# A change to a kernel

A Trainium2 kernel in raw Bass for eight cores. Each change is traced through the code before it is run; then its result is given, and at the end why.

## The inputs

From the reference program:

~~~python
kernel_name = 'mk_recurrent_d1_jaxref_r8_1c3831'
~~~

The reference program's inputs, by name, type and shape, before any split over the cores:

~~~text
L0_attn_x: float32 [32, 256, 128]
L0_attn_rel_pos: float32 [16, 256]
L0_attn_in_proj_w: float32 [384, 128]
L0_attn_in_proj_b: float32 [384]
L0_attn_out_w: float32 [128, 128]
L0_attn_out_b: float32 [128]
L0_attn_w1: float32 [512, 128]
L0_attn_b1: float32 [512]
L0_attn_w2: float32 [128, 512]
L0_attn_b2: float32 [128]
L0_attn_ln1_g: float32 [128]
L0_attn_ln1_b: float32 [128]
L0_attn_ln2_g: float32 [128]
L0_attn_ln2_b: float32 [128]
L0_ffn_W_r: float32 [128, 128]
L0_ffn_W_k: float32 [128, 128]
L0_ffn_W_v: float32 [128, 128]
L0_ffn_mu_r: float32 [128]
L0_ffn_mu_k: float32 [128]
~~~

## The kernel

This version passes the check below. Parts that the changes do not touch are left out, as marked.

~~~python
from contextlib import ExitStack
import numpy as np
import concourse.bass as bass
from concourse import mybir
CORES = 8
ALL_BATCHES, SEQ, EMB, HEADS = 32, 256, 128, 16
BATCHES = ALL_BATCHES // CORES
PAIRS = BATCHES // 2
LAST, LATE = BATCHES - 1, BATCHES - 2
HEAD_DIM = EMB // HEADS
TILE = 128
TT = SEQ // TILE
HIDDEN = 4 * EMB
FT = HIDDEN // TILE
EPS = 1e-5
BOTH_SCALE, BOTH_OFFSET = 1 + EPS, EPS * EPS
MASKED = -1e30
QSCALE = HEAD_DIM ** -0.5
HALF = HEADS // 2
GROUP = 4
ROWS = 32
GROUPS = HEADS // GROUP
ALL_GROUPS = BATCHES * GROUPS
SCORES = TILE + SEQ
UNITS = 3
SQUARE = 32
TURN_LAG = 1
VALUE_LAG = 2
CHAIN = 5
THIRD_BY_VECTOR = (1, 4, 8, 11, 12)
HELD = 4
WARM_PRODUCTS = 11
HOLD_PRODUCTS = 4
C_ID = 0
C_WQ = C_ID + EMB
C_WK_ATT = C_WQ + EMB
C_BQ = C_WK_ATT + EMB
C_BK = C_BQ + 1
# ... lines 39 to 42 left out
C_MR = C_L2 + 1
C_MK = C_MR + 1
C_BV = C_MK + 1
C_B1 = C_BV + 1
C_MASK = C_B1 + FT
C_MIX = C_MASK + GROUPS
C_WV_ATT = C_MIX
C_WR = C_WV_ATT + EMB
C_WK = C_WR + EMB
C_WV = C_WK + EMB
C_MLP = C_WV + EMB
C_WO = C_MLP
C_W1 = C_WO + EMB
C_W2 = C_W1 + HIDDEN
C_BO = C_W2 + HIDDEN
C_B2 = C_BO + EMB
C_ALL = C_B2 + EMB
F32 = mybir.dt.float32
BF16 = mybir.dt.bfloat16
ALU = mybir.AluOpType
ACT = mybir.ActivationFunctionType
def group_heads(grp):
    return [grp // 2 * HALF + 2 * j + grp % 2 for j in range(GROUP)]
def first_step(b):
    return (b + 1) * GROUPS - 1 + VALUE_LAG
def gated_block(nc, x, consts, rel_qk, out):
    with ExitStack() as ctx:
        def sb(name, shape, dt=F32):
            return ctx.enter_context(nc.sbuf_tensor(name, shape, dt))
        def sem(name):
            return ctx.enter_context(nc.semaphore(name))
# ... lines 74 to 103 left out
        prob = sb("prob", [128, HELD, UNITS, 512])
        heads = sb("heads", [128, 2, SEQ // SQUARE, 2, 2, HEAD_DIM])
        rsum = sb("rsum", [128, 2, SEQ // SQUARE, 2])
        on = sb("on", [128, SEQ // SQUARE, 2, 2, HEAD_DIM])
        bo = sb("bo", [128, EMB])
        onT = sb("onT", [128, SEQ])
# ... lines 110 to 122 left out
        bank = {name: ctx.enter_context(nc.psum_tensor(name, [128, 512], F32))
                for name in ("psS0", "psS1", "psS2", "psS3", "psB0", "psB1", "psP", "psQ")}
        s_x = [sem(f"s_xin{b}") for b in range(BATCHES)]
        s_cqk, s_cmix, s_cmlp = sem("s_cqk"), sem("s_cmix"), sem("s_cmlp")
# ... lines 127 to 141 left out
        s_again2, s_again3 = sem("s_again2"), sem("s_again3")
        s_pv, s_heads, s_rsum, s_on = sem("s_pv"), sem("s_heads"), sem("s_rsum"), sem("s_on")
        s_onT, s_attps, s_bvps, s_bo = sem("s_onT"), sem("s_attps"), sem("s_bvps"), sem("s_bo")
        s_xb, s_x1, s_st2, s_mv2 = sem("s_xb"), sem("s_x1"), sem("s_st2"), sem("s_mv2")
        s_var2, s_ln2, s_mean2 = sem("s_var2"), sem("s_ln2"), sem("s_mean2")
        s_xh2, s_x1b = sem("s_xh2"), sem("s_x1b")
        s_x2Tps, s_xmT, s_upps = sem("s_x2Tps"), sem("s_xmT"), sem("s_upps")
        s_h, s_hv = sem("s_h"), sem("s_hv")
        s_dnps, s_gy, s_gated, s_base = sem("s_dnps"), sem("s_gy"), sem("s_gated"), sem("s_base")
        s_halves = sem("s_halves")
        s_yo = [sem(f"s_yo{b}") for b in range(BATCHES)]
        s_out = [sem(f"s_out{b}") for b in range(BATCHES)]
        def col(c):
            return cst[:, c:c + 1]
        def spread(c):
            return cst[:, c:c + EMB].unsqueeze(1).to_broadcast([128, TT, EMB])
        def thirds(g):
            by_vector = sum(done <= g for done in THIRD_BY_VECTOR)
            return (s_again2, by_vector) if g in THIRD_BY_VECTOR else (s_less2, g + 1 - by_vector)
        def fourths(g):
            return (s_again3, 1) if g == ALL_GROUPS - 1 else (s_less3, g + 1)
        def chains(s):
            return [(b, s - first_step(b)) for b in range(BATCHES) if -2 <= s - first_step(b) <= CHAIN]
        XH_BANK = ["psB0", "psQ", "psP", "psP"]
        XN0_BANK = ["psP", "psQ", "psP", "psP"]
        QK_BANK = [None, "psQ", "psB1", "psB1"]
        V_BANK = ["psP", "psP"]
        MIX_K_BANK = ["psP", "psP"]
        MIX_R_BANK = ["psQ", "psB1"]
        MIX_Y_BANK = ["psQ", "psB1"]
        BIAS_BANK = "psQ"
        ATTEND_BANK = ["psP", "psQ", "psQ", "psS0"]
        MIDDLE_BANK = ["psP", "psP", "psP", "psS3"]
        UP_BANK = [("psP", "psQ"), ("psP", "psQ"), ("psS1", "psS2")]
        DOWN_BANK = ["psP", "psP", "psP"]
        LAST_UP_BANK = ["psS0", "psS1", "psS2", "psB1"]
        LAST_DOWN_BANK = ["psB0", "psQ"]
        def q_source(b):
            return bank["psQ" if b == 0 else QK_BANK[b]][:, 0:SEQ]
        def k_source(b):
            return bank["psB1"][:, 0:SEQ] if b == 0 else bank[QK_BANK[b]][:, SEQ:2 * SEQ]
        block = ctx.enter_context(nc.Block())
        @block.sync
        def _(sp):
            xv = x.rearrange("b (t p) e -> b p t e", p=TILE)
            ov = out.rearrange("b (t p) e -> b p t e", p=TILE)
            def load_x(b):
                sp.dma_start(xin[:, b], xv[b]).then_inc(s_x[b], 16)
            def load_rel(grp):
                rows = slice(grp * GROUP, (grp + 1) * GROUP)
                sp.dma_start(relA[:, rows], rel_qk[:, rows]).then_inc(s_relA[grp], 16)
            def store_out(b):
                sp.wait_ge(s_yo[b], 1)
                sp.dma_start(ov[b], yo[:, b % 2]).then_inc(s_out[b], 16)
            def store_half(b, t):
                sp.wait_ge(s_halves, t + 1)
                sp.dma_start(ov[b, :, t], yo[:, b % 2, t]).then_inc(s_out[b], 16)
            load_x(0)
            sp.dma_start(cst[:, 0:C_MIX], consts[:, 0:C_MIX]).then_inc(s_cqk, 16)
            load_x(1)
# ... lines 202 to 207 left out
            sp.dma_start(cst[:, C_MLP:C_ALL], consts[:, C_MLP:C_ALL]).then_inc(s_cmlp, 16)
            for b in range(LAST):
                store_out(b)
            for t in range(TT):
                store_half(LAST, t)
            for b in range(BATCHES):
                sp.wait_ge(s_out[b], 16 * TT if b == LAST else 16)
        @block.gpsimd
        def _(pool):
            def power(b0, b1, n):
                pool.wait_ge(s_lna, n)
                nc.gpsimd.tensor_tensor(rstd[:, :, b0:b1], lna[:, :, b0:b1], neghalf[:, :, b0:b1],
                                        ALU.pow).then_inc(s_rstd, 1)
            def norm0(b):
                pool.wait_ge(s_rstd, min(b + 2, 4))
                pool.wait_ge(s_negmean, min(b + 1, 3))
                for t in range(TT):
                    ins = nc.gpsimd.tensor_scalar(xn0[:, b, t], xin[:, b, t], negmean[:, b, t:t + 1],
                                                  rstd[:, 0, b, t:t + 1], ALU.add, ALU.mult)
                ins.then_inc(s_xn0[b], 1)
            def keys_apart(b):
                first = 0 if b else 1
                pool.wait_ge(s_kT, b + 1)
                shape = [128, GROUPS - first, SEQ]
                nc.gpsimd.tensor_tensor(kM[:, b, first:GROUPS], kT[:, b].unsqueeze(1).to_broadcast(shape),
                                        cst[:, C_MASK + first:C_MASK + GROUPS].unsqueeze(2).to_broadcast(shape),
                                        ALU.mult).then_inc(s_km, 1)
            def differences(p):
                pool.wait_ge(s_xn0T, 2 * p + 2)
                if p:
                    pool.wait_ge(s_xk, p)
                    pool.wait_ge(s_xr, p)
                both = slice(2 * p, 2 * p + 2)
                nc.gpsimd.tensor_tensor(dx[:], xn0T[:, both, 1:SEQ + 1], xn0T[:, both, 0:SEQ],
                                        ALU.subtract).then_inc(s_dx, 1)
            def square(p):
                pool.wait_ge(s_krelu, p + 1)
                nc.gpsimd.tensor_tensor(krelu[:], krelu[:], krelu[:], ALU.mult).then_inc(s_kact, 1)
            def less_max(g):
                pool.wait_ge(s_max, GROUP * g + 2)
                for t, keys in enumerate((slice(0, TILE), slice(TILE, SCORES))):
                    rows = score[:, g % 2, 0:2, keys]
                    top = negmax[:, GROUP * g:GROUP * g + 2, t].unsqueeze(2).to_broadcast(list(rows.shape))
                    ins = nc.gpsimd.tensor_tensor(rows, top, rows, ALU.subtract)
                ins.then_inc(s_less01, 1)
            def residual(b):
                pool.wait_ge(s_bo, 1)
                pool.wait_ge(s_xn0[b], 1)
                if b:
                    pool.wait_ge(s_x1, TT * b)
                bias = bo[:].unsqueeze(1).to_broadcast([128, TT, EMB])
                nc.gpsimd.tensor_tensor(xb[:], xn0[:, b], bias, ALU.add).then_inc(s_xb, 1)
            def power2(b):
                pool.wait_ge(s_var2, b + 1)
                nc.gpsimd.tensor_tensor(lnb[:, 1], lnb[:, 0], neghalf[:, 0, 0], ALU.pow).then_inc(s_ln2, 1)
            def norm2(b):
                nc.gpsimd.tensor_scalar(lnb[:, 2], mv2[:, :, 0], -1.0, 1.0, ALU.mult, ALU.mult).then_inc(s_mean2, 1)
                pool.wait_ge(s_ln2, b + 1)
                pool.wait_ge(s_mean2, b + 1)
                if b:
                    pool.wait_ge(s_x2Tps, b)
                for t in range(TT):
                    ins = nc.gpsimd.tensor_scalar(xh2[:, t], x1[:, b % 2, t], lnb[:, 2, t:t + 1],
                                                  lnb[:, 1, t:t + 1], ALU.add, ALU.mult)
                ins.then_inc(s_xh2, 1)
            def without_down(b):
                pool.wait_ge(s_cmlp, 16)
                pool.wait_ge(s_x1, TT * (b + 1))
                nc.gpsimd.tensor_tensor(x1b[:], x1[:, b % 2], spread(C_B2), ALU.add).then_inc(s_x1b, 1)
                pool.wait_ge(s_x1b, b + 1)
                pool.wait_ge(s_gate, b // 2 + 1)
                nc.gpsimd.tensor_tensor(gated[:], x1b[:], gate[:, b].rearrange("p (t e) -> p t e", t=TT),
                                        ALU.mult).then_inc(s_gated, 1)
                pool.wait_ge(s_gated, b + 1)
                nc.gpsimd.tensor_tensor(base[:, b % 2], gated[:], xin[:, b], ALU.add).then_inc(s_base, 1)
            def finish(b):
                pool.wait_ge(s_gy, b + 1)
                pool.wait_ge(s_base, b + 1)
                if b >= 2:
                    pool.wait_ge(s_out[b - 2], 16)
                nc.gpsimd.tensor_tensor(yo[:, b % 2], gy[:], base[:, b % 2], ALU.add).then_inc(s_yo[b], 1)
# ... lines 289 to 299 left out
            power(1, 2, 2)
            norm0(1)
            pool.wait_ge(s_cqk, 16)
            keys_apart(0)
            for s in range(ALL_GROUPS):
                if s in (7, 11):
                    power2(s // GROUPS - 1)
                    norm2(s // GROUPS - 1)
                less_max(s)
                if s == 0:
                    power(2, BATCHES, 3)
                if s == 1:
                    norm0(2)
                    norm0(3)
                if s == 2:
                    differences(0)
                    keys_apart(1)
                if s == 5:
                    square(0)
                if s == 6:
                    keys_apart(2)
                if s == 7:
                    differences(1)
                if s == 8:
                    without_down(0)
                if s == 10:
                    keys_apart(3)
                if s == 11:
                    square(1)
                if s == 12:
                    without_down(1)
                    finish(0)
                if s == 14:
                    power2(LATE)
                    norm2(LATE)
                if s == 15:
                    finish(1)
                if s in (5, 9, 13):
                    residual(s // GROUPS - 1)
            residual(LAST)
            without_down(LATE)
            power2(LAST)
            pool.wait_ge(s_xh2, BATCHES)
            without_down(LAST)
            finish(LATE)
        @block.scalar
        def _(act):
            def turned(b):
                act.wait_ge(s_xhps, b + 1)
                if b:
                    act.wait_ge(s_xn0ps, b + 1)
                nc.scalar.activation(xn1T[:, b], bank[XH_BANK[b]][:, 0:SEQ], ACT.Identity, scale=col(C_G1),
                                     bias=col(C_L1)).then_inc(s_xn1T, 1)
            def turned0(b):
                act.wait_ge(s_fill, 2)
                act.wait_ge(s_xn0ps, b + 1)
                nc.scalar.activation(xn0T[:, b, 1:SEQ + 1], bank[XN0_BANK[b]][:, SEQ:2 * SEQ],
                                     ACT.Copy).then_inc(s_xn0T, 1)
            def queries(b):
                act.wait_ge(s_qps, b + 1)
                if b:
                    act.wait_ge(s_kaps, b + 1)
                nc.scalar.activation(qT[:, b], q_source(b), ACT.Identity, scale=QSCALE, bias=bqs[:]).then_inc(s_q, 1)
            def keys(b):
                nc.scalar.activation(kT[:, b], k_source(b), ACT.Identity, bias=col(C_BK)).then_inc(s_kT, 1)
            def values(p):
                act.wait_ge(s_vps, p + 1)
                dst = vst[:, 2 * p:2 * p + 2].rearrange("p s t h w -> p (s t h w)")
                dst = bass.AP(dst.tensor, dst.offset,
                              [list(dst.ap[0]), [64, 2 * TT * HEADS // 2], [32 + HEAD_DIM, 2], [1, HEAD_DIM]])
                nc.scalar.activation(dst, bank[V_BANK[p]][:].rearrange("p (m g w) -> p m g w", g=2, w=HEAD_DIM),
                                     ACT.Copy).then_inc(s_v, 1)
            def relu_k(p):
                act.wait_ge(s_kps, p + 1)
                if p:
                    act.wait_ge(s_yps, p)
                nc.scalar.activation(krelu[:], bank[MIX_K_BANK[p]][:], ACT.Relu, scale=0.5).then_inc(s_krelu, 1)
            def tanh_r(p):
                act.wait_ge(s_rps, p + 1)
                nc.scalar.activation(thr[:, p], bank[MIX_R_BANK[p]][:], ACT.Tanh, scale=0.5).then_inc(s_thr, 1)
            def tanh_y(p):
                act.wait_ge(s_y2, p + 1)
                if p:
                    act.wait_ge(s_gate, p)
                nc.scalar.activation(thy[:], thr[:, p], ACT.Tanh).then_inc(s_thy, 1)
            def less_max(g, j, done):
                n = GROUP * g + j
                act.wait_ge(s_max, n + 1)
                for t, keys in enumerate((slice(0, TILE), slice(TILE, SCORES))):
                    rows = score[:, g % 2, j, keys]
                    ins = nc.scalar.activation(rows, rows, ACT.Identity, scale=-1.0, bias=negmax[:, n, t:t + 1])
                ins.then_inc(done, 1)
            def exponentiate(g, i):
                act.wait_ge(s_turned, UNITS * g + i + 1)
                if g >= HELD:
                    act.wait_ge(s_pv, g // 2 - 1)
                nc.scalar.activation(prob[:, g % HELD, i], bank[f"psB{i % 2}"][:], ACT.Exp).then_inc(s_prob, 1)
            def take_middle(b):
                act.wait_ge(s_x2Tps, b + 1)
                if b:
                    act.wait_ge(s_upps, 2 * b)
                nc.scalar.activation(xmT[:], bank[MIDDLE_BANK[b]][:, 0:SEQ], ACT.Identity, scale=col(C_G2),
                                     bias=col(C_L2)).then_inc(s_xmT, 1)
            def hidden(b, i):
                act.wait_ge(s_upps, 2 * b + i + 1)
                if b:
                    act.wait_ge(s_dnps, b)
                ps = bank[UP_BANK[b][i]]
                for j in range(2):
                    k = 2 * i + j
                    ins = nc.scalar.activation(hT[:, k], ps[:, j * SEQ:(j + 1) * SEQ], ACT.Relu, bias=col(C_B1 + k))
                ins.then_inc(s_h, 1)
# ... lines 412 to 418 left out
            act.wait_ge(s_first, 1)
            keys(0)
            for s in range(ALL_GROUPS):
                g = s - TURN_LAG
                if s == 0:
                    turned0(0)
                    turned(1)
                    turned0(1)
                if s == 2:
                    queries(1)
                    keys(1)
                if s == 4:
                    turned(3)
                    turned0(3)
                if s == 5:
                    tanh_r(0)
                if s == 6:
                    queries(2)
                    keys(2)
                if s == 8:
                    take_middle(0)
                if s == 9:
                    hidden(0, 1)
                if s == 10:
                    queries(3)
                    keys(3)
                if s == 12:
                    tanh_r(1)
                    take_middle(1)
                if s == 13:
                    hidden(1, 1)
                if g >= 0:
                    exponentiate(g, 0)
                    if s == 6:
                        values(1)
                    if s == 10:
                        relu_k(1)
                    exponentiate(g, 1)
                if s == 8:
                    tanh_y(0)
                if s == 14:
                    tanh_y(1)
                if s not in THIRD_BY_VECTOR:
                    less_max(s, 2, s_less2)
                if s == 1:
                    act.wait_ge(s_fill, 5)
                    values(0)
                if s == 2:
                    turned(2)
                    turned0(2)
                if s == 4:
                    relu_k(0)
                if s == 8:
                    hidden(0, 0)
                if s == 12:
                    hidden(1, 0)
                if g >= 0 and s % 2 == 0:
                    exponentiate(g, 2)
                if s < ALL_GROUPS - 1:
                    less_max(s, 3, s_less3)
                if s % 2 == 1:
                    exponentiate(g, 2)
            take_middle(LATE)
            for i in range(UNITS):
                exponentiate(ALL_GROUPS - 1, i)
            hidden(LATE, 0)
            hidden(LATE, 1)
            take_middle(LAST)
            for k in range(0, FT, 2):
                act.wait_ge(s_upps, 2 * LAST + k + 1)
                if k == 0:
                    act.wait_ge(s_dnps, LAST)
                nc.scalar.activation(hT[:, k], bank[LAST_UP_BANK[k]][:, 0:SEQ], ACT.Relu,
                                     bias=col(C_B1 + k)).then_inc(s_h, 1)
        @block.vector
        def _(dve):
            def token_stats(b):
                dve.wait_ge(s_x[b], 16)
                for t in range(TT):
                    ins = nc.vector.bn_stats(stats[:, b, t], xin[:, b, t])
                ins.then_inc(s_stats, 1)
            def token_means(b):
                dve.wait_ge(s_stats, b + 1)
                for t in range(TT):
                    ins = nc.vector.bn_aggr(mv[:, b, t], stats[:, b, t])
                ins.then_inc(s_mv, 1)
            def norm_args(b0, b1):
                dve.wait_ge(s_mv, b1)
                v = mv[:, b0:b1, :, 1]
                nc.vector.tensor_scalar(lna[:, 1, b0:b1], v, BOTH_SCALE, BOTH_OFFSET, ALU.mult, ALU.add)
                nc.vector.tensor_scalar(lna[:, 0, b0:b1], v, EPS, None, ALU.add).then_inc(s_lna, 1)
                nc.vector.tensor_scalar(negmean[:, b0:b1], mv[:, b0:b1, :, 0], -1.0, None,
                                        ALU.mult).then_inc(s_negmean, 1)
            def norm1(b):
                if b >= 2:
                    dve.wait_ge(s_xhps, b - 1)
                for t in range(TT):
                    ins = nc.vector.tensor_scalar(xh[:, b % 2, t], xin[:, b, t], mv[:, b, t, 0:1],
                                                  rstd[:, 1, b, t:t + 1], ALU.subtract, ALU.mult)
                ins.then_inc(s_xh, 1)
            def first_keys(g0, g1):
                dve.wait_ge(s_kaps, 1)
                shape = [128, g1 - g0, SEQ]
                nc.vector.scalar_tensor_tensor(out=kM[:, 0, g0:g1], in0=k_source(0).unsqueeze(1).to_broadcast(shape),
                                               scalar=col(C_BK),
                                               in1=cst[:, C_MASK + g0:C_MASK + g1].unsqueeze(2).to_broadcast(shape),
                                               op0=ALU.add, op1=ALU.mult).then_inc(s_first, 1)
            def mix(p, dst, c, done, used):
                both = slice(2 * p, 2 * p + 2)
                dve.wait_ge(s_dx, p + 1)
                if p:
                    dve.wait_ge(used, p)
                nc.vector.scalar_tensor_tensor(out=dst[:], in0=dx[:], scalar=col(c), in1=xn0T[:, both, 0:SEQ],
                                               op0=ALU.mult, op1=ALU.add).then_inc(done, 1)
            def product(p):
                dve.wait_ge(s_yps, p + 1)
                dve.wait_ge(s_thr, p + 1)
                nc.vector.scalar_tensor_tensor(out=thr[:, p], in0=thr[:, p], scalar=1.0, in1=bank[MIX_Y_BANK[p]][:],
                                               op0=ALU.add, op1=ALU.mult).then_inc(s_y2, 1)
            def gates(p):
                dve.wait_ge(s_thy, p + 1)
                nc.vector.scalar_tensor_tensor(out=gate[:, 2 * p:2 * p + 2].rearrange("p b n -> p (b n)"), in0=thy[:],
                                               scalar=1.0, in1=thr[:, p], op0=ALU.add, op1=ALU.mult).then_inc(s_gate, 1)
            def row_max(n):
                g, j = n // GROUP, n % GROUP
                if g < GROUPS and j == 0:
                    dve.wait_ge(s_relA[g], 16)
                if g >= 2:
                    dve.wait_ge(s_turned, UNITS * (g - 1))
                dve.wait_ge(s_sps, n + 1)
                for t, keys in enumerate((slice(0, TILE), slice(TILE, SCORES))):
                    ins = nc.vector.tensor_tensor_reduce(
                        out=score[:, g % 2, j, keys], in0=bank[f"psS{j}"][:, keys],
                        in1=relA[:, n % HEADS, SEQ - (t + 1) * TILE:SEQ], scale=-1.0, scalar=-MASKED,
                        op0=ALU.add, op1=ALU.min, accum_out=negmax[:, n, t:t + 1])
                ins.then_inc(s_max, 1)
            def less_max(g, j, done):
                n = GROUP * g + j
                dve.wait_ge(s_max, n + 1)
                for t, keys in enumerate((slice(0, TILE), slice(TILE, SCORES))):
                    ins = nc.vector.scalar_tensor_tensor(
                        out=score[:, g % 2, j, keys], in0=bank[f"psS{j}"][:, keys], scalar=negmax[:, n, t:t + 1],
                        in1=relA[:, n % HEADS, SEQ - (t + 1) * TILE:SEQ], op0=ALU.add, op1=ALU.add)
                ins.then_inc(done, 1)
            def turn_heads(b, u):
                dve.wait_ge(s_pv, 2 * b + u + 1)
                nc.vector.transpose(heads[:, u].rearrange("p n i g w -> p (n i g w)"),
                                    bank["psQ"][:, 0:SEQ]).then_inc(s_heads, 1)
            def normalise(b, u):
                dve.wait_ge(s_heads, 2 * b + u + 1)
                nc.vector.reciprocal(rsum[:, u], heads[:, u, :, 1, :, 0]).then_inc(s_rsum, 1)
                dve.wait_ge(s_rsum, 2 * b + u + 1)
                nc.vector.tensor_tensor(
                    on[:, :, u], heads[:, u, :, 0],
                    rsum[:, u].unsqueeze(3).to_broadcast([128, SEQ // SQUARE, 2, HEAD_DIM]), ALU.mult).then_inc(s_on, 1)
            def turn_back(b):
                dve.wait_ge(s_on, 2 * b + 2)
                if b:
                    dve.wait_ge(s_attps, b)
                nc.vector.transpose(onT[:], on[:].rearrange("p n u g w -> p (n u g w)")).then_inc(s_onT, 1)
            def add_biases():
                dve.wait_ge(s_bvps, 1)
                nc.vector.tensor_tensor(bo[:], bank[BIAS_BANK][:, 0:EMB], cst[:, C_BO:C_BO + EMB],
                                        ALU.add).then_inc(s_bo, 1)
            def middle_stats(b):
                dve.wait_ge(s_attps, b + 1)
                dve.wait_ge(s_xb, b + 1)
                if b >= 2:
                    dve.wait_ge(s_x1b, b - 1)
                for t in range(TT):
                    nc.vector.tensor_tensor(x1[:, b % 2, t], bank[ATTEND_BANK[b]][:, t * EMB:(t + 1) * EMB],
                                            xb[:, t], ALU.add).then_inc(s_x1, 1)
                for t in range(TT):
                    dve.wait_ge(s_x1, TT * b + t + 1)
                    nc.vector.bn_stats(stats2[:, t], x1[:, b % 2, t]).then_inc(s_st2, 1)
                if b:
                    dve.wait_ge(s_xh2, b)
                for t in range(TT):
                    dve.wait_ge(s_st2, TT * b + t + 1)
                    ins = nc.vector.bn_aggr(mv2[:, t], stats2[:, t])
                ins.then_inc(s_mv2, 1)
                dve.wait_ge(s_mv2, b + 1)
                nc.vector.tensor_scalar(lnb[:, 0], mv2[:, :, 1], EPS, None, ALU.add).then_inc(s_var2, 1)
            def norm2(b):
                dve.wait_ge(s_ln2, b + 1)
                dve.wait_ge(s_x2Tps, b)
                for t in range(TT):
                    ins = nc.vector.tensor_scalar(xh2[:, t], x1[:, b % 2, t], mv2[:, t, 0:1], lnb[:, 1, t:t + 1],
                                                  ALU.subtract, ALU.mult)
                ins.then_inc(s_xh2, 1)
            def relu(k, ps):
                return nc.vector.tensor_scalar(hT[:, k], ps, col(C_B1 + k), 0.0, ALU.add, ALU.max)
            def gate_down(b):
                dve.wait_ge(s_dnps, b + 1)
                dve.wait_ge(s_gate, b // 2 + 1)
                if b:
                    dve.wait_ge(s_yo[b - 1], 1)
                ps = bank[DOWN_BANK[b]]
                nc.vector.tensor_tensor(gy[:], ps[:, 0:SEQ].rearrange("p (t e) -> p t e", t=TT),
                                        gate[:, b].rearrange("p (t e) -> p t e", t=TT), ALU.mult).then_inc(s_gy, 1)
            nc.vector.memset(idle[:], 0.0).then_inc(s_idle, 1)
            nc.vector.memset(vst[:, 0], 0.0).then_inc(s_vfill, 1)
            token_stats(0)
            token_means(0)
            norm_args(0, 1)
            dve.wait_ge(s_rstd, 1)
            norm1(0)
            dve.wait_ge(s_cqk, 16)
            nc.vector.tensor_scalar(bqs[:], col(C_BQ), QSCALE, None, ALU.mult).then_inc(s_bq, 1)
            token_stats(1)
            token_means(1)
            norm_args(1, 2)
            dve.wait_ge(s_rstd, 2)
            for t in range(TT):
                ins = nc.vector.tensor_scalar(xn0[:, 0, t], xin[:, 0, t], mv[:, 0, t, 0:1], rstd[:, 0, 0, t:t + 1],
                                              ALU.subtract, ALU.mult)
            ins.then_inc(s_xn0[0], 1)
            first_keys(0, 1)
            dve.wait_ge(s_rstd, 3)
            norm1(1)
            for s in range(ALL_GROUPS):
                for j in range(GROUP):
                    row_max(s * GROUP + j)
                if s in THIRD_BY_VECTOR:
                    less_max(s, 2, s_again2)
                if s == ALL_GROUPS - 1:
                    less_max(s, 3, s_again3)
                for b, at in chains(s):
                    if at == -2:
                        turn_heads(b, 0)
                        normalise(b, 0)
                    if at == 0:
                        turn_heads(b, 1)
                        normalise(b, 1)
                        turn_back(b)
                    if at == 1:
                        middle_stats(b)
                if s == 10:
                    gate_down(0)
                if s == 13:
                    gate_down(1)
                if s == 0:
                    for b in range(2, BATCHES):
                        token_stats(b)
                    for b in range(2, BATCHES):
                        token_means(b)
                    norm_args(2, BATCHES)
                if s == 1:
                    dve.wait_ge(s_rstd, 4)
                    norm1(2)
                if s == 2:
                    add_biases()
                    norm1(3)
                if s == 3:
                    mix(0, xkT, C_MK, s_xk, s_kps)
                    mix(0, xrT, C_MR, s_xr, s_rps)
                if s == 6:
                    product(0)
                if s == 8:
                    gates(0)
                    mix(1, xkT, C_MK, s_xk, s_kps)
                if s == 9:
                    mix(1, xrT, C_MR, s_xr, s_rps)
                if s == 12:
                    product(1)
                if s == 15:
                    gates(1)
            turn_heads(LAST, 1)
            normalise(LAST, 1)
            turn_back(LAST)
            middle_stats(LAST)
            norm2(LAST)
            gate_down(LATE)
            for k in range(1, FT, 2):
                dve.wait_ge(s_upps, 2 * LAST + k + 1)
                if k == 1:
                    dve.wait_ge(s_dnps, LAST)
                relu(k, bank[LAST_UP_BANK[k]][:, 0:SEQ]).then_inc(s_hv, 1)
            dve.wait_ge(s_yo[LATE], 1)
            dve.wait_ge(s_out[LAST - 2], 16)
            dve.wait_ge(s_base, BATCHES)
            for t in range(TT):
                dve.wait_ge(s_dnps, LAST + t + 1)
                nc.vector.tensor_tensor(gy[:, t], bank[LAST_DOWN_BANK[t]][:, 0:EMB],
                                        gate[:, LAST, t * EMB:(t + 1) * EMB], ALU.mult).then_inc(s_gy, 1)
            for t in range(TT):
                dve.wait_ge(s_gy, LAST + t + 1)
                nc.vector.tensor_tensor(yo[:, LAST % 2, t], gy[:, t], base[:, LAST % 2, t],
                                        ALU.add).then_inc(s_halves, 1)
        @block.tensor
        def _(pe):
            released = {}
            def claim(name, *by):
                for done, value in released.get(name, ()):
                    pe.wait_ge(done, value)
                released[name] = by
                return bank[name]
            def turn(dst, src):
                return nc.tensor.transpose(dst, src, ident)
            def weights(c, n=EMB):
                return cst[:, c:c + n]
            def keep_warm(n):
                for _ in range(n):
                    nc.tensor.matmul(bank["psS3"][:], idle[:, 0:128], idle[:], start=True, stop=True)
            def turn_normed(b):
                if b:
                    ps = claim(XH_BANK[b], (s_xn1T, b + 1), (s_xn0T, b + 1))
                else:
                    ps = claim(XH_BANK[b], (s_xn1T, b + 1))
                pe.wait_ge(s_xh, b + 1)
                for t in range(TT):
                    ins = turn(ps[:, t * TILE:(t + 1) * TILE], xh[:, b % 2, t])
                ins.then_inc(s_xhps, 1)
            def turn_normed0(b):
                ps = bank[XN0_BANK[b]] if b else claim(XN0_BANK[b], (s_xn0T, 1))
                pe.wait_ge(s_xn0[b], 1)
                for t in range(TT):
                    ins = turn(ps[:, SEQ + t * TILE:SEQ + (t + 1) * TILE], xn0[:, b, t])
                ins.then_inc(s_xn0ps, 1)
            def project_qk(b):
                if b == 0:
                    claim("psQ", (s_q, 1))
                    claim("psB1", (s_first, 1), (s_kT, 1))
                else:
                    claim(QK_BANK[b], (s_q, b + 1), (s_kT, b + 1))
                pe.wait_ge(s_xn1T, b + 1)
                nc.tensor.matmul(q_source(b), weights(C_WQ), xn1T[:, b], start=True, stop=True).then_inc(s_qps, 1)
                nc.tensor.matmul(k_source(b), weights(C_WK_ATT), xn1T[:, b], start=True, stop=True).then_inc(s_kaps, 1)
            def project_v(p):
                ps = claim(V_BANK[p], (s_v, p + 1))
                pe.wait_ge(s_cmix, 16)
                pe.wait_ge(s_xn1T, 2 * p + 2)
                for n in range(2 * TT):
                    b, t = 2 * p + n // TT, n % TT
                    ins = nc.tensor.matmul(ps[:, n * EMB:(n + 1) * EMB], xn1T[:, b, t * TILE:(t + 1) * TILE],
                                           weights(C_WV_ATT), start=True, stop=True)
                ins.then_inc(s_vps, 1)
            def mix_k(p):
                ps = claim(MIX_K_BANK[p], (s_krelu, p + 1))
                pe.wait_ge(s_xk, p + 1)
                nc.tensor.matmul(ps[:], weights(C_WK), xkT[:], start=True, stop=True).then_inc(s_kps, 1)
            def mix_r(p):
                ps = claim(MIX_R_BANK[p], (s_thr, p + 1))
                pe.wait_ge(s_xr, p + 1)
                for n in range(2 * TT):
                    ins = nc.tensor.matmul(ps[:, n * EMB:(n + 1) * EMB],
                                           xrT[:, n // TT, n % TT * TILE:(n % TT + 1) * TILE], weights(C_WR),
                                           start=True, stop=True)
                ins.then_inc(s_rps, 1)
            def mix_y(p):
                ps = claim(MIX_Y_BANK[p], (s_y2, p + 1))
                pe.wait_ge(s_kact, p + 1)
                for n in range(2 * TT):
                    ins = nc.tensor.matmul(ps[:, n * EMB:(n + 1) * EMB], krelu[:, n * TILE:(n + 1) * TILE],
                                           weights(C_WV), start=True, stop=True)
                ins.then_inc(s_yps, 1)
            def scores(g):
                b, grp = g // GROUPS, g % GROUPS
                if b and grp == 0:
                    pe.wait_ge(s_q, b + 1)
                    pe.wait_ge(s_km, b + 1)
# ... lines 780 to 784 left out
                for j in range(GROUP):
                    rows = slice(ROWS * j, ROWS * (j + 1))
                    if j == 2 and g in THIRD_BY_VECTOR:
                        ps = claim("psS2", thirds(g))
                    elif j == 3 and g == ALL_GROUPS - 1:
                        ps = claim("psS3", fourths(g))
                    else:
                        ps = claim(f"psS{j}", (s_max, GROUP * g + j + 1))
                    nc.tensor.matmul(ps[:, 0:TILE], qT[rows, b, 0:TILE], kM[rows, b, grp, 0:TILE], start=True, stop=True)
                for j in range(GROUP):
                    rows = slice(ROWS * j, ROWS * (j + 1))
                    nc.tensor.matmul(bank[f"psS{j}"][:, TILE:SCORES], qT[rows, b, TILE:SEQ], kM[rows, b, grp, :],
                                     start=True, stop=True).then_inc(s_sps, 1)
            def turn_scores(g, i):
                ps = claim(f"psB{i % 2}", (s_prob, UNITS * g + i + 1))
                if i == 0:
                    pe.wait_ge(s_less01, g + 1)
                if i == 1:
                    for done, value in (thirds(g), fourths(g)):
                        pe.wait_ge(done, value)
                for n in range(GROUP):
                    if i == 2:
                        rows = score[:, g % 2, n, SEQ:SCORES]
                    else:
                        rows = score[:, g % 2, 2 * i + n // 2, n % 2 * TILE:(n % 2 + 1) * TILE]
                    ins = turn(ps[:, n * TILE:(n + 1) * TILE], rows)
                ins.then_inc(s_turned, 1)
            def weigh_values(p):
                b, u = p // 2, p % 2
                ps = claim("psQ", (s_heads, p + 1))
                if u == 0:
                    pe.wait_ge(s_v, b // 2 + 1)
                for gg in range(2):
                    g = 2 * p + gg
                    pe.wait_ge(s_prob, UNITS * (g + 1))
                    for kt in range(TT):
                        for j in range(GROUP):
                            w = vst[:, b, kt, group_heads(g % GROUPS)[j], :]
                            if kt == 0:
                                o = ps[ROWS * j:ROWS * (j + 1), 0:SEQ]
                                pr = prob[:, g % HELD, j // 2, (j % 2) * SEQ:(j % 2 + 1) * SEQ]
                            else:
                                o = ps[ROWS * j:ROWS * (j + 1), TILE:SEQ]
                                pr = prob[:, g % HELD, 2, j * TILE:(j + 1) * TILE]
                            ins = nc.tensor.matmul(o, w, pr, start=(gg == 0 and kt == 0),
                                                   stop=(gg == 1 and kt == 1), skip_group_check=True)
                ins.then_inc(s_pv, 1)
            def weigh_bias():
                ps = claim(BIAS_BANK, (s_bo, 1))
                pe.wait_ge(s_cmlp, 16)
                nc.tensor.matmul(ps[:, 0:EMB], col(C_BV).to_broadcast([128, TILE]), weights(C_WO), start=True,
                                 stop=True).then_inc(s_bvps, 1)
            def attend(b):
                ps = claim(ATTEND_BANK[b], (s_x1, TT * (b + 1)))
                pe.wait_ge(s_onT, b + 1)
                pe.wait_ge(s_cmlp, 16)
                for t in range(TT):
                    ins = nc.tensor.matmul(ps[:, t * EMB:(t + 1) * EMB], onT[:, t * TILE:(t + 1) * TILE],
                                           weights(C_WO), start=True, stop=True)
                ins.then_inc(s_attps, 1)
            def turn_middle(b):
                ps = claim(MIDDLE_BANK[b], (s_xmT, b + 1))
                pe.wait_ge(s_xh2, b + 1)
                for t in range(TT):
                    ins = turn(ps[:, t * TILE:(t + 1) * TILE], xh2[:, t])
                ins.then_inc(s_x2Tps, 1)
            def up(b, i):
                ps = claim(UP_BANK[b][i], (s_h, 2 * b + i + 1))
                pe.wait_ge(s_xmT, b + 1)
                for j in range(2):
                    ins = nc.tensor.matmul(ps[:, j * SEQ:(j + 1) * SEQ], weights(C_W1 + (2 * i + j) * TILE), xmT[:],
                                           start=True, stop=True)
                ins.then_inc(s_upps, 1)
            def down_half(b, t):
                ps = claim(DOWN_BANK[b], (s_gy, b + 1)) if t == 0 else bank[DOWN_BANK[b]]
                for k in range(FT):
                    if k % 2 == 0:
                        pe.wait_ge(s_h, 2 * b + k // 2 + 1)
                    ins = nc.tensor.matmul(ps[:, t * EMB:(t + 1) * EMB], hT[:, k, t * TILE:(t + 1) * TILE],
                                           weights(C_W2 + k * EMB), start=(k == 0), stop=(k == FT - 1))
                if t == TT - 1:
                    ins.then_inc(s_dnps, 1)
            def last_up(k):
                ps = claim(LAST_UP_BANK[k])
                pe.wait_ge(s_xmT, BATCHES)
                nc.tensor.matmul(ps[:, 0:SEQ], weights(C_W1 + k * TILE), xmT[:], start=True,
                                 stop=True).then_inc(s_upps, 1)
            def last_down(k):
                done = k // 2 + 1
                if k % 2 == 0:
                    pe.wait_ge(s_h, 2 * LAST + done)
                else:
                    pe.wait_ge(s_hv, done)
                for t in range(TT):
                    ins = nc.tensor.matmul(bank[LAST_DOWN_BANK[t]][:, 0:EMB], hT[:, k, t * TILE:(t + 1) * TILE],
                                           weights(C_W2 + k * EMB), start=(k == 0), stop=(k == FT - 1))
                    if k == FT - 1:
                        ins.then_inc(s_dnps, 1)
# ... lines 883 to 887 left out
            for s in range(ALL_GROUPS):
                scores(s)
                if s >= TURN_LAG:
                    turn_scores(s - TURN_LAG, 0)
                    turn_scores(s - TURN_LAG, 1)
                if s % 2 == 1 and s >= 3:
                    weigh_values((s - 3) // 2)
                    turn_scores(s - TURN_LAG, 2)
# ... lines 896 to 912 left out
                if s in (8, 12):
                    up(s // GROUPS - 2, 0)
                if s == 9:
                    mix_k(1)
                if s == 1 or s % 2 == 0 and s:
                    turn_scores(s - TURN_LAG, 2)
                if s == 1:
                    project_qk(1)
                if s == 2:
                    weigh_bias()
                if s == 4:
                    mix_r(0)
                if s == 5:
                    project_qk(2)
                if s == 6:
                    mix_y(0)
                if s in (8, 12):
                    up(s // GROUPS - 2, 1)
                if s == 9:
                    project_qk(3)
                if s == 10:
                    down_half(0, 0)
                    down_half(0, 1)
                if s == 13:
                    down_half(1, 0)
                    down_half(1, 1)
                if s == 11:
                    mix_r(1)
                if s == 12:
                    mix_y(1)
            g = ALL_GROUPS - 1
            turn_scores(g, 0)
            turn_scores(g, 1)
            up(LATE, 0)
            turn_scores(g, 2)
            weigh_values(2 * LAST + 1)
            up(LATE, 1)
            attend(LAST)
            down_half(LATE, 0)
            down_half(LATE, 1)
            keep_warm(HOLD_PRODUCTS)
            turn_middle(LAST)
            for name in LAST_DOWN_BANK:
                claim(name)
            last_up(0)
            last_up(1)
            for k in range(FT):
                if k + 2 < FT:
                    last_up(k + 2)
                last_down(k)
def kernel(**inputs):
    import concourse.bacc as _bacc
    from concourse.bass_utils import run_bass_kernel_spmd as _run
    a = {k: np.asarray(v) for k, v in inputs.items()}
    def t(w):
        return np.ascontiguousarray(w.T)
    def row(v):
        return np.tile(v[None, :], (128, 1))
    def column(v):
        return v[:, None]
    by_tile = np.array([group_heads(grp) for grp in range(GROUPS)])
    order = (by_tile.T[:, :, None] * HEAD_DIM + np.arange(HEAD_DIM)).reshape(-1)
    mask = (np.arange(EMB)[:, None] // HEAD_DIM % GROUPS == np.arange(GROUPS)[None, :]).astype(np.float32)
    w_q, w_k, w_v = a["L0_attn_in_proj_w"].reshape(3, EMB, EMB)
    b_q, b_k, b_v = a["L0_attn_in_proj_b"].reshape(3, EMB)
    turned = np.arange(EMB).reshape(2, GROUP, 2, HEAD_DIM).transpose(1, 0, 2, 3).reshape(-1)
    w2 = t(a["L0_attn_w2"]).reshape(FT, TILE, EMB).transpose(1, 0, 2).reshape(TILE, HIDDEN)
    consts = np.ascontiguousarray(np.concatenate([
# ... lines 981 to 992 left out
    args = [nc.dram_tensor("in_x", (BATCHES, SEQ, EMB), F32, kind="ExternalInput").ap()]
    args += [nc.dram_tensor(name, v.shape, F32, kind="ExternalInput").ap() for name, v in shared.items()]
    args.append(nc.dram_tensor("out_0", (BATCHES, SEQ, EMB), F32, kind="ExternalOutput").ap())
# ... lines 996 to 1000 left out
~~~

## The check

Each version is built for the chip and then run in the instruction-level simulator with its race detector on. The run must end, and the outputs must be finite and agree with the reference within bounds. A version can fail by a data race, a semaphore race, a deadlock, NaN or inf, wrong values, a read of memory that it has not written, or a refusal by the build. The simulator fills memory that was never written with NaN and refuses most reads of bytes that still belong to an earlier tile.

## Change 1, to the kernel above

~~~diff
--- before.py
+++ after.py
@@ -167,12 +167,12 @@
         QK_BANK = [None, "psQ", "psB1", "psB1"]
         V_BANK = ["psP", "psP"]
         MIX_K_BANK = ["psP", "psP"]
-        MIX_R_BANK = ["psQ", "psB1"]
+        MIX_R_BANK = ["psB1", "psB1"]
         MIX_Y_BANK = ["psQ", "psB1"]
         BIAS_BANK = "psQ"
         ATTEND_BANK = ["psP", "psQ", "psQ", "psS0"]
         MIDDLE_BANK = ["psP", "psP", "psP", "psS3"]
-        UP_BANK = [("psP", "psQ"), ("psP", "psQ"), ("psS1", "psS2")]
+        UP_BANK = [("psP", "psB1"), ("psP", "psB1"), ("psS1", "psS2")]
         DOWN_BANK = ["psP", "psP", "psP"]
         LAST_UP_BANK = ["psS0", "psS1", "psS2", "psB1"]
         LAST_DOWN_BANK = ["psB0", "psQ"]
@@ -323,9 +323,8 @@
                 if s == 8:
                     without_down(0)
                 if s == 10:
+                    square(1)
                     keys_apart(3)
-                if s == 11:
-                    square(1)
                 if s == 12:
                     without_down(1)
                     finish(0)
@@ -442,8 +441,9 @@
                 if s == 10:
                     queries(3)
                     keys(3)
+                if s == 11:
+                    tanh_r(1)
                 if s == 12:
-                    tanh_r(1)
                     take_middle(1)
                 if s == 13:
                     hidden(1, 1)
@@ -560,6 +560,17 @@
                         out=score[:, g % 2, j, keys], in0=bank[f"psS{j}"][:, keys], scalar=negmax[:, n, t:t + 1],
                         in1=relA[:, n % HEADS, SEQ - (t + 1) * TILE:SEQ], op0=ALU.add, op1=ALU.add)
                 ins.then_inc(done, 1)
+            def normalise_both(b):
+                dve.wait_ge(s_pv, 2 * b + 2)
+                nc.vector.transpose(heads[:].rearrange("p u n i g w -> p (u n i g w)"),
+                                    bank["psQ"][:]).then_inc(s_heads, 2)
+                dve.wait_ge(s_heads, 2 * b + 2)
+                nc.vector.reciprocal(rsum[:], heads[:, :, :, 1, :, 0]).then_inc(s_rsum, 2)
+                dve.wait_ge(s_rsum, 2 * b + 2)
+                for u in range(2):
+                    nc.vector.tensor_tensor(
+                        on[:, :, u], heads[:, u, :, 0],
+                        rsum[:, u].unsqueeze(3).to_broadcast([128, SEQ // SQUARE, 2, HEAD_DIM]), ALU.mult).then_inc(s_on, 1)
             def turn_heads(b, u):
                 dve.wait_ge(s_pv, 2 * b + u + 1)
                 nc.vector.transpose(heads[:, u].rearrange("p n i g w -> p (n i g w)"),
@@ -637,6 +648,8 @@
             dve.wait_ge(s_rstd, 3)
             norm1(1)
             for s in range(ALL_GROUPS):
+                if s == 12:
+                    product(1)
                 for j in range(GROUP):
                     row_max(s * GROUP + j)
                 if s in THIRD_BY_VECTOR:
@@ -644,12 +657,11 @@
                 if s == ALL_GROUPS - 1:
                     less_max(s, 3, s_again3)
                 for b, at in chains(s):
-                    if at == -2:
+                    if at == -2 and b == LAST:
                         turn_heads(b, 0)
                         normalise(b, 0)
                     if at == 0:
-                        turn_heads(b, 1)
-                        normalise(b, 1)
+                        normalise_both(b)
                         turn_back(b)
                     if at == 1:
                         middle_stats(b)
@@ -679,8 +691,6 @@
                     mix(1, xkT, C_MK, s_xk, s_kps)
                 if s == 9:
                     mix(1, xrT, C_MR, s_xr, s_rps)
-                if s == 12:
-                    product(1)
                 if s == 15:
                     gates(1)
             turn_heads(LAST, 1)
@@ -811,7 +821,9 @@
                 ins.then_inc(s_turned, 1)
             def weigh_values(p):
                 b, u = p // 2, p % 2
-                ps = claim("psQ", (s_heads, p + 1))
+                whole = b < LAST
+                ps = bank["psQ"] if whole and u else claim("psQ", (s_heads, 2 * b + 2 if whole else p + 1))
+                tokens = u * SEQ if whole else 0
                 if u == 0:
                     pe.wait_ge(s_v, b // 2 + 1)
                 for gg in range(2):
@@ -821,10 +833,10 @@
                         for j in range(GROUP):
                             w = vst[:, b, kt, group_heads(g % GROUPS)[j], :]
                             if kt == 0:
-                                o = ps[ROWS * j:ROWS * (j + 1), 0:SEQ]
+                                o = ps[ROWS * j:ROWS * (j + 1), tokens:tokens + SEQ]
                                 pr = prob[:, g % HELD, j // 2, (j % 2) * SEQ:(j % 2 + 1) * SEQ]
                             else:
-                                o = ps[ROWS * j:ROWS * (j + 1), TILE:SEQ]
+                                o = ps[ROWS * j:ROWS * (j + 1), tokens + TILE:tokens + SEQ]
                                 pr = prob[:, g % HELD, 2, j * TILE:(j + 1) * TILE]
                             ins = nc.tensor.matmul(o, w, pr, start=(gg == 0 and kt == 0),
                                                    stop=(gg == 1 and kt == 1), skip_group_check=True)
@@ -936,9 +948,9 @@
                 if s == 13:
                     down_half(1, 0)
                     down_half(1, 1)
+                if s == 10:
+                    mix_r(1)
                 if s == 11:
-                    mix_r(1)
-                if s == 12:
                     mix_y(1)
             g = ALL_GROUPS - 1
             turn_scores(g, 0)
~~~

### Trace

**Step 1. The hunks.**
- Bank tables: `MIX_R_BANK[0]` goes from psQ to psB1. The second entry of `UP_BANK[0]` and `UP_BANK[1]` goes from psQ to psB1.
- Pool: `square(1)` moves from s=11 to s=10, ahead of `keys_apart(3)`.
- Scalar: `tanh_r(1)` moves from s=12 to s=11.
- Vector: new `normalise_both(b)` on psQ, `heads`, `rsum` and `on`, with increments of 2 on `s_heads` and `s_rsum`.
- Vector: `product(1)` moves from the end of s=12 to its head.
- Vector: chains use `normalise_both` at at=0. The at=-2 half remains only for b=LAST.
- Tensor: `weigh_values` puts u=1 at psQ columns 256:512 for b<LAST, with one claim per batch.
- Tensor: `mix_r(1)` moves to s=10 and `mix_y(1)` to s=11.

Lines 896 to 912, 780 to 784 and 883 to 887 are left out. They hold some PE calls, seemingly `attend`, `turn_middle`, `mix_k(0)` and `project_v`. Nothing is assumed about them beyond the bank tables and the waits inside the printed functions.

**Step 2. Who holds psQ between the two halves?** `first_step(b)` is 4b+5, and `weigh_values((s-3)//2)` runs at odd s. So p0 and p1 fall at s=3 and 5, p2 and p3 at 7 and 9, p4 and p5 at 11 and 13, and p6 at 15. With u=1, `ps = bank["psQ"] if whole and u` makes no claim, so no psQ user may stand in between: its own claim would wait for `s_heads` of `2 * b + 2`, which needs the u=1 half behind it on PE. The old ones were `mix_r(0)` at s=4 and `up(.,1)` at s=8 and 12, and all three now use psB1. `mix_y(0)` at s=6 lies between batches. `weigh_bias` is at s=2 and `project_qk(1)` at s=1. `attend(1)` and `attend(2)` wait `s_onT` of 2 and 3, which come from `turn_back` at vector s=9 and 13. They therefore need p3 or p5 to be finished, and must stand after those on the PE queue. Before p4, `released["psQ"]` would hold `(s_x1, 4)`, met at vector s=10. No printed user falls inside a pair.

**Step 3. Accumulation bits.** u=1 starts with `start=(gg == 0 and kt == 0)` in the bank and quadrants that hold the finished u=0 sums. The Trainium skill's PSUM page says such a start clears the bits of the whole bank in the quadrants written, but not the data. The u=0 group has had all its matmuls, since MATMULs complete in program order. Within u=1, each quadrant j gets its own start over 256:512, then kt=1 adds to 384:512, then gg=1 adds to both. No later start in that quadrant cuts the group. Columns end at 512, which is one bank of fp32.

**Step 4. Reader layout.** `heads` is [128,2,8,2,2,8], so 512 elements per partition, matching `bank["psQ"][:]`. In 32×32 blocks, columns 0:256 fill blocks 0..7 (u=0) and columns 256:512 fill blocks 8..15 (u=1). This is exactly the `p (u n i g w)` order. `reciprocal` reads [128,2,8,2] with steps 256, 32 and 8, and writes [128,2,8,2]; that is three free dims. The multiplies are the old ones. All 512 columns in all four quadrants were written, since each j fills 32 rows. VectorE may read fp32 PSUM, and it has a single PSUM input here.

**Step 5. Counts.** `s_heads` goes 2, 4, 6, then 7 and 8 from `turn_heads(LAST, .)`. `s_rsum` does the same. `s_on` rises by two single steps per batch. Waits: `2 * b + 2` gives 2, 4, 6; the claims for b<LAST use the same values; p6 registers 7 and p7 registers 8. `normalise(LAST, 0)` waits 7. All agree. Is an increment of 2 legal on a compute instruction? The skill's overview says compute semaphores step by 1, beside 16 for DMA. `then_inc` takes a count, and nothing printed shows the builder refusing 2. This stays a small doubt of the build kind.

**Step 6. Reuse of `heads`, `rsum`, `on`.** `normalise_both(1)` overwrites `heads` after the multiplies of batch 0. `turn_back(0)` waited `s_on` 2, so both multiplies had completed. `on` is rewritten after `middle_stats(0)` waited `s_attps` 1, and that matmul waited `s_onT` 1. Both are ordered by completion.

**Step 7. psB1, first trips.** s=4: `turn_scores(3,1)` registers `s_prob` 11, then `mix_r(0)` claims psB1 and waits 11. Scalar issues `exponentiate(3,1)` at s=4 with no need of `mix_r`. `mix_r(0)` registers `(s_thr, 1)`. `turn_scores(4,1)` at s=5 waits for it, and scalar runs `tanh_r(0)` at the head of s=5, before `exponentiate(4,0)`. No cycle appears.

s=8: `up(0,1)` waits `s_prob` 23, which is `exponentiate(7,1)` at scalar s=8. It registers `s_h` 2. `hidden(0,0)` follows at scalar s=8, and `hidden(0,1)` opens s=9 before `exponentiate(8,0)`. `turn_scores(8,1)` at s=9 then goes. The order of the two `s_h` increments matches `2 * b + i + 1`. s=12 repeats this with 35 and 4.

**Step 8. psB1, the second mix.** s=9: `project_qk(3)` registers `s_q` 4 and `s_kT` 4, served at the head of scalar s=10. s=10: `turn_scores(9,1)` registers `s_prob` 29. `mix_r(1)` stands after `down_half(0, .)`, waits 29 and `s_xr` 2 (vector s=9), and registers `s_thr` 2. `tanh_r(1)` opens scalar s=11, ahead of `exponentiate(10,0)`, so `turn_scores(10,1)` can follow. Had `tanh_r(1)` stayed at s=12, scalar would have waited on a turn that waits on it; the move closes that.

s=11: `mix_y(1)` waits `s_prob` 32 and `s_kact` 2. `square(1)` on Pool at s=10 needs `s_krelu` 2, from `relu_k(1)` inside scalar s=10, which needs `mix_k(1)` from PE s=9. `mix_y(1)` registers `s_y2` 2, and `turn_scores(11,1)` at s=12 waits for it.

**Step 9. `product(1)` at the head of vector s=12.** It waits `s_yps` 2 from the end of PE s=11 and `s_thr` 2 from scalar s=11. Does PE need vector s=12 before `mix_y(1)`? `scores(11)` needs maxima from s=10, and `thirds(10)` and `fourths(10)` come from scalar. None of these is in vector s=12, and vector s=11 has no chain work. At the old place, after the maxima, vector would also have been reachable, but the PE turn would have sat longer. `thr[:, 1]` is rewritten after the `s_thr` wait, and `tanh_y(1)` at scalar s=14 waits `s_y2` 2.

**Step 10. Pool order.** `square(1)` before `keys_apart(3)` delays `s_km` 4, needed by `scores(12)`. Its chain ends in PE s=9 and scalar s=10, both earlier. `krelu` is overwritten by `relu_k(1)` only after `s_yps` 1, and `square(1)` follows `s_krelu` 2.

**Step 11. The tail.** p6 claims psQ behind `attend(2)` with `s_x1` 6, met at vector s=14. `turn_heads(LAST, 0)` at s=15 reads 0:SEQ, where `tokens = 0` for LAST. p7 waits `s_heads` 7. `LAST_DOWN_BANK` psQ waits 8, and psB1 is claimed last behind `exponentiate(15,1)`. All are reachable.

**Step 12. Weighing.** No cycle, collision or miscount was found. The riskiest new access is the unclaimed u=1 write into psQ while u=0 sums lie there. It is closed by `claim("psQ", (s_heads, 2 * b + 2 ...` and by the bank tables that take `mix_r(0)` and `up(.,1)` off psQ. What remains is the increment of 2 and the unseen PE lines. The forecast is that it will pass.

Verdict before the run: it passes the check (chance of passing: 86 in 100).

### Result

The version passed the check. It also gave the right result on a Trainium2 chip.

## Why change 1 passed

A near version deadlocked:

~~~text
DeadlockException: Deadlock detected!
simulate(): machine quiescent with 7 timeline(s) still parked — deadlock:
  Core 0: PE waits for DVE, DVE waits for PE.
  Core 0: PE is stuck at I-1769 (EventSemaphore, just before kernel.py:727): s_y2 (Sem146) is 1 and must be >= 2. DVE I-980 (TensorScalarPtr, kernel.py:536) would add 1, but comes 10 instructions after I-964, where DVE is stuck.
  Core 0: DVE is stuck at I-964 (EventSemaphore, just before kernel.py:600): s_attps (Sem163) is 2 and must be >= 3. PE I-1778 (Matmult, kernel.py:854) would add 1, but comes 7 instructions after I-1769, where PE is stuck; 1 more instruction would add to it.
[cut]
~~~

From that version to this one:

~~~diff
--- before.py
+++ after.py
@@ -324,7 +324,6 @@
                     without_down(0)
                 if s == 10:
+                    square(1)
                     keys_apart(3)
-                if s == 11:
-                    square(1)
                 if s == 12:
                     without_down(1)
@@ -443,6 +442,7 @@
                     queries(3)
                     keys(3)
+                if s == 11:
+                    tanh_r(1)
                 if s == 12:
-                    tanh_r(1)
                     take_middle(1)
                 if s == 13:
@@ -457,4 +457,6 @@
                 if s == 8:
                     tanh_y(0)
+                if s == 14:
+                    tanh_y(1)
                 if s not in THIRD_BY_VECTOR:
                     less_max(s, 2, s_less2)
@@ -467,6 +469,4 @@
                 if s == 4:
                     relu_k(0)
-                if s == 15:
-                    tanh_y(1)
                 if s == 8:
                     hidden(0, 0)
@@ -649,4 +649,6 @@
             norm1(1)
             for s in range(ALL_GROUPS):
+                if s == 12:
+                    product(1)
                 for j in range(GROUP):
                     row_max(s * GROUP + j)
@@ -690,6 +692,4 @@
                 if s == 9:
                     mix(1, xrT, C_MR, s_xr, s_rps)
-                if s == 14:
-                    product(1)
                 if s == 15:
                     gates(1)
@@ -949,7 +949,7 @@
                     down_half(1, 0)
                     down_half(1, 1)
+                if s == 10:
+                    mix_r(1)
                 if s == 11:
-                    mix_r(1)
-                if s == 13:
                     mix_y(1)
             g = ALL_GROUPS - 1
~~~

The rule comes from the code: an engine runs its list in order, so the release behind a `claim` must not sit after work that needs what PE issues later. The tightest place is the second mix on psB1. `mix_y(1)` ends PE s=11 and registers `(s_y2, 2)`; `turn_scores(11, 1)` at s=12 waits for it. `product(1)` now heads vector s=12, and vector s=11 has no `middle_stats`, so nothing from later on PE is needed first.

In the near version `mix_y(1)` ended PE s=13 and `product(1)` stood after the chains of vector s=14. There `chains` first runs `middle_stats(2)`, whose `dve.wait_ge(s_attps, b + 1)` wants 3. That matches the message: DVE stuck at I-964 on `s_attps` 2 of 3, PE at I-1769 on `s_y2` 1 of 2. The PE wait is likely `turn_scores(13, 1)`; `attend(2)`, whose call is left out, is 9 ids later by I-1778, past the wait.

`product(1)` could not move alone to the head of vector s=12: with `mix_y(1)` at s=13 it would wait for PE work that needs vector s=12's maxima (not run). With `mix_r(1)` at s=10, `tanh_r(1)` must precede `exponentiate(10, 1)`.

The trace in hindsight. Steps 8 and 9 decided it: they follow `mix_r(1)`, `tanh_r(1)`, `mix_y(1)` and `product(1)` through psB1, and the values 29, 32 and 2 recount. Step 9 asks the right question but does not name `middle_stats(2)`, the wait that caught the near version. Step 12 ranks the unclaimed psQ half as riskiest; its closing in steps 2 and 3 also holds. Step 2 leans on the left-out place of `attend`, bounding it by `s_onT`. Step 5's doubt is settled: the increments of 2 build, pass the simulator, and the chip's result was right. Step 9's remark on the old place of `product(1)` under the new `mix_y(1)` is not run.

To carry over. When a PSUM bank's user moves to another step, find the next claim of that bank and check that the releasing instruction stands, on its engine, ahead of every wait met only by work that PE issues after that claim.
